# Down-projection weight preparation: the last row tile moved from VectorE to GpSimd, and the peak-squares pass rescheduled with a new scratch area

A Trainium2 kernel in raw Bass, reviewed for correctness before it was run.

## The reference

~~~python
import numpy as np
import jax
import jax.numpy as jnp
def _softmax(x, axis=-1):
    return jax.nn.softmax(x, axis=axis)
def _gelu(x):
    return jax.nn.gelu(x, approximate=True)
def _silu(x):
    return jax.nn.silu(x)
def _sigmoid(x):
    return jax.nn.sigmoid(x)
def _layernorm(x, axis=-1, eps=1e-05):
    m = jnp.mean(x, axis=axis, keepdims=True)
    v = jnp.var(x, axis=axis, keepdims=True)
    return (x - m) / jnp.sqrt(v + eps)
def _scatter_add(tgt, idx, src, axis=0):
    return tgt.at[idx].add(src)
def _segment_sum(src, seg, n):
    return jax.ops.segment_sum(src, seg, n)
kernel_name = 'mk_prb_d1_jaxref_r4_ab9545'
def setup_inputs(seed: int=0):
    np.random.seed(seed)
    _w = jnp.asarray
    def _L0_attn_setup():
        import jax, jax.numpy as jnp
        import numpy as np
        D_MODEL = 512
        D_STATE = 64
        D_CONV = 4
        EXPAND = 2
        HEADDIM = 64
        NGROUPS = 1
        CHUNK = 64
        D_INNER = D_MODEL * EXPAND
        NHEADS = D_INNER // HEADDIM
        D_IN_PROJ = 2 * D_INNER + 2 * NGROUPS * D_STATE + NHEADS
        BATCH, SEQLEN = (2, 1024)
        RMS_EPS = 1e-06
        def elu_plus_one(x):
            return jax.nn.elu(x) + 1.0
        def softplus(x):
            return jnp.where(x > 20, x, jnp.log1p(jnp.exp(x)))
        def causal_conv1d(x, w, b):
            Bsz, L, Dn = x.shape
            k = w.shape[0]
            xp = jnp.transpose(jnp.pad(x, ((0, 0), (k - 1, 0), (0, 0))), (0, 2, 1))
            kern = jnp.transpose(w, (1, 0))[:, None, :]
            y = jax.lax.conv_general_dilated(xp, kern, (1,), 'VALID', feature_group_count=Dn, dimension_numbers=('NCH', 'OIH', 'NCH'))
            return jnp.transpose(y, (0, 2, 1)) + b
        def ssd_chunked(q, k, v, a, chunk_size):
            Bsz, H, L, N = q.shape
            S = chunk_size
            C = L // S
            qc = q.reshape(Bsz, H, C, S, N)
            kc = k.reshape(Bsz, H, C, S, N)
            vc = v.reshape(Bsz, H, C, S, -1)
            la = jnp.log(a).reshape(Bsz, H, C, S)
            cs = jnp.cumsum(la, axis=-1)
            causal = jnp.tril(jnp.ones((S, S), bool))
            logdec = jnp.where(causal, cs[..., :, None] - cs[..., None, :], -jnp.inf)
            att = jnp.einsum('bhcsn,bhctn->bhcst', qc, kc) * jnp.exp(logdec)
            y_intra = jnp.einsum('bhcst,bhctp->bhcsp', att, vc)
            total = cs[..., -1]
            k_scaled = kc * jnp.exp(total[..., None, None] - cs[..., None])
            states = jnp.einsum('bhcsn,bhcsp->bhcnp', k_scaled, vc)
            d_t = jnp.moveaxis(jnp.exp(total), 2, 0)
            s_t = jnp.moveaxis(states, 2, 0)
            def step(h, inp):
                d, s = inp
                return (d[..., None, None] * h + s, h)
            _, h_prev = jax.lax.scan(step, jnp.zeros_like(s_t[0]), (d_t, s_t))
            h_prev = jnp.moveaxis(h_prev, 0, 2)
            y_inter = jnp.einsum('bhcsn,bhcnp->bhcsp', qc * jnp.exp(cs)[..., None], h_prev)
            return (y_intra + y_inter).reshape(Bsz, H, L, -1)
        key = jax.random.key(seed)
        k0, k1, k2, k3 = jax.random.split(key, 4)
        u = jax.random.normal(k0, (BATCH, SEQLEN, D_MODEL), jnp.float32)
        in_proj_w = jax.random.normal(k1, (D_MODEL, D_IN_PROJ), jnp.float32) / np.sqrt(D_MODEL)
        conv_weight = jax.random.normal(k2, (D_CONV, D_INNER), jnp.float32) / np.sqrt(D_CONV)
        conv_bias = jnp.zeros((D_INNER,), jnp.float32)
        A_log = jnp.log(jnp.linspace(1.0, 16.0, NHEADS)).astype(jnp.float32)
        dt_init = jnp.exp(jnp.linspace(np.log(0.001), np.log(0.1), NHEADS))
        dt_bias = (dt_init + jnp.log(-jnp.expm1(-dt_init))).astype(jnp.float32)
        D_param = jnp.ones((NHEADS,), jnp.float32)
        norm_scale = jnp.ones((D_INNER,), jnp.float32)
        out_proj_w = jax.random.normal(k3, (D_INNER, D_MODEL), jnp.float32) / np.sqrt(D_INNER)
        return dict(u=u, in_proj_w=in_proj_w, conv_weight=conv_weight, conv_bias=conv_bias, A_log=A_log, dt_bias=dt_bias, D_param=D_param, norm_scale=norm_scale, out_proj_w=out_proj_w)
    _L0_attn_in = _L0_attn_setup()
    def _L0_ffn_setup():
        import jax, jax.numpy as jnp
        import numpy as np
        HIDDEN = 512
        INTER = 2048
        SCALE = 64.0
        def fwht(x):
            orig_shape = x.shape
            n = orig_shape[-1]
            x = x.reshape(-1, n)
            h = 1
            while h < n:
                x = x.reshape(-1, n // (2 * h), 2, h)
                a, b = (x[:, :, 0, :], x[:, :, 1, :])
                x = jnp.stack([a + b, a - b], axis=2).reshape(-1, n)
                h *= 2
            return (x / jnp.sqrt(jnp.asarray(n, x.dtype))).reshape(orig_shape)
        key = jax.random.key(seed)
        ks = jax.random.split(key, 8)
        inp = jax.random.normal(ks[0], (4, 512, HIDDEN), dtype=jnp.float32)
        SU_ug = jnp.where(jax.random.bernoulli(ks[1], 0.5, (HIDDEN,)), 1.0, -1.0).astype(jnp.float32)
        SU_dp = jnp.where(jax.random.bernoulli(ks[2], 0.5, (INTER,)), 1.0, -1.0).astype(jnp.float32)
        Wscale_ug = jax.random.uniform(ks[3], (2 * INTER,), jnp.float32, 0.5, 1.5)
        Wscale_dp = jax.random.uniform(ks[4], (HIDDEN,), jnp.float32, 0.5, 1.5)
        W_up = jax.random.normal(ks[5], (INTER, HIDDEN), dtype=jnp.float32) * 0.02
        W_gate = jax.random.normal(ks[6], (INTER, HIDDEN), dtype=jnp.float32) * 0.02
        W_down = jax.random.normal(ks[7], (HIDDEN, INTER), dtype=jnp.float32) * 0.02
        return {'input': inp, 'SU_ug': SU_ug, 'SU_dp': SU_dp, 'Wscale_ug': Wscale_ug, 'Wscale_dp': Wscale_dp, 'W_up': W_up, 'W_gate': W_gate, 'W_down': W_down}
    _L0_ffn_in = _L0_ffn_setup()
    _d = {'L0_attn_u': _L0_attn_in['u'], 'L0_attn_in_proj_w': _L0_attn_in['in_proj_w'], 'L0_attn_conv_weight': _L0_attn_in['conv_weight'], 'L0_attn_conv_bias': _L0_attn_in['conv_bias'], 'L0_attn_A_log': _L0_attn_in['A_log'], 'L0_attn_dt_bias': _L0_attn_in['dt_bias'], 'L0_attn_D_param': _L0_attn_in['D_param'], 'L0_attn_norm_scale': _L0_attn_in['norm_scale'], 'L0_attn_out_proj_w': _L0_attn_in['out_proj_w'], 'L0_ffn_SU_ug': _L0_ffn_in['SU_ug'], 'L0_ffn_SU_dp': _L0_ffn_in['SU_dp'], 'L0_ffn_Wscale_ug': _L0_ffn_in['Wscale_ug'], 'L0_ffn_Wscale_dp': _L0_ffn_in['Wscale_dp'], 'L0_ffn_W_up': _L0_ffn_in['W_up'], 'L0_ffn_W_gate': _L0_ffn_in['W_gate'], 'L0_ffn_W_down': _L0_ffn_in['W_down']}
    _x0 = _d['L0_attn_u']
    _d['L0_attn_u'] = jax.random.normal(jax.random.fold_in(jax.random.key(seed), 1), (2, 2048, 512), dtype=_x0.dtype)
    del _x0
    return _d
def reference(L0_attn_u, L0_attn_in_proj_w, L0_attn_conv_weight, L0_attn_conv_bias, L0_attn_A_log, L0_attn_dt_bias, L0_attn_D_param, L0_attn_norm_scale, L0_attn_out_proj_w, L0_ffn_SU_ug, L0_ffn_SU_dp, L0_ffn_Wscale_ug, L0_ffn_Wscale_dp, L0_ffn_W_up, L0_ffn_W_gate, L0_ffn_W_down):
    def _L0_attn_ref(u, in_proj_w, conv_weight, conv_bias, A_log, dt_bias, D_param, norm_scale, out_proj_w):
        import jax, jax.numpy as jnp
        import numpy as np
        D_MODEL = 512
        D_STATE = 64
        D_CONV = 4
        EXPAND = 2
        HEADDIM = 64
        NGROUPS = 1
        CHUNK = 64
        D_INNER = D_MODEL * EXPAND
        NHEADS = D_INNER // HEADDIM
        D_IN_PROJ = 2 * D_INNER + 2 * NGROUPS * D_STATE + NHEADS
        BATCH, SEQLEN = (2, 1024)
        RMS_EPS = 1e-06
        def elu_plus_one(x):
            return jax.nn.elu(x) + 1.0
        def softplus(x):
            return jnp.where(x > 20, x, jnp.log1p(jnp.exp(x)))
        def causal_conv1d(x, w, b):
            Bsz, L, Dn = x.shape
            k = w.shape[0]
            xp = jnp.transpose(jnp.pad(x, ((0, 0), (k - 1, 0), (0, 0))), (0, 2, 1))
            kern = jnp.transpose(w, (1, 0))[:, None, :]
            y = jax.lax.conv_general_dilated(xp, kern, (1,), 'VALID', feature_group_count=Dn, dimension_numbers=('NCH', 'OIH', 'NCH'))
            return jnp.transpose(y, (0, 2, 1)) + b
        def ssd_chunked(q, k, v, a, chunk_size):
            Bsz, H, L, N = q.shape
            S = chunk_size
            C = L // S
            qc = q.reshape(Bsz, H, C, S, N)
            kc = k.reshape(Bsz, H, C, S, N)
            vc = v.reshape(Bsz, H, C, S, -1)
            la = jnp.log(a).reshape(Bsz, H, C, S)
            cs = jnp.cumsum(la, axis=-1)
            causal = jnp.tril(jnp.ones((S, S), bool))
            logdec = jnp.where(causal, cs[..., :, None] - cs[..., None, :], -jnp.inf)
            att = jnp.einsum('bhcsn,bhctn->bhcst', qc, kc) * jnp.exp(logdec)
            y_intra = jnp.einsum('bhcst,bhctp->bhcsp', att, vc)
            total = cs[..., -1]
            k_scaled = kc * jnp.exp(total[..., None, None] - cs[..., None])
            states = jnp.einsum('bhcsn,bhcsp->bhcnp', k_scaled, vc)
            d_t = jnp.moveaxis(jnp.exp(total), 2, 0)
            s_t = jnp.moveaxis(states, 2, 0)
            def step(h, inp):
                d, s = inp
                return (d[..., None, None] * h + s, h)
            _, h_prev = jax.lax.scan(step, jnp.zeros_like(s_t[0]), (d_t, s_t))
            h_prev = jnp.moveaxis(h_prev, 0, 2)
            y_inter = jnp.einsum('bhcsn,bhcnp->bhcsp', qc * jnp.exp(cs)[..., None], h_prev)
            return (y_intra + y_inter).reshape(Bsz, H, L, -1)
        Bsz, L, _ = u.shape
        zxBCdt = u @ in_proj_w
        splits = [D_INNER, 2 * D_INNER, 2 * D_INNER + NGROUPS * D_STATE, 2 * D_INNER + 2 * NGROUPS * D_STATE]
        z, x, B_proj, C_proj, dt_logits = jnp.split(zxBCdt, splits, axis=-1)
        x = jax.nn.silu(causal_conv1d(x, conv_weight, conv_bias))
        B_mat = elu_plus_one(B_proj.reshape(Bsz, L, NGROUPS, D_STATE))
        C_mat = elu_plus_one(C_proj.reshape(Bsz, L, NGROUPS, D_STATE))
        hpg = NHEADS // NGROUPS
        B_mat = jnp.repeat(B_mat, hpg, axis=2)
        C_mat = jnp.repeat(C_mat, hpg, axis=2)
        dt = softplus(dt_logits + dt_bias)
        a = jnp.exp(-dt * jnp.exp(A_log))
        x_heads = x.reshape(Bsz, L, NHEADS, HEADDIM)
        q = jnp.transpose(C_mat, (0, 2, 1, 3))
        k = jnp.transpose(B_mat, (0, 2, 1, 3))
        v = jnp.transpose(x_heads, (0, 2, 1, 3))
        a_t = jnp.transpose(a, (0, 2, 1))
        y = ssd_chunked(q, k, v, a_t, CHUNK)
        y = y + D_param[None, :, None, None] * v
        y = jnp.transpose(y, (0, 2, 1, 3)).reshape(Bsz, L, D_INNER)
        y = y * jax.lax.rsqrt(jnp.mean(y * y, axis=-1, keepdims=True) + RMS_EPS) * norm_scale
        y = y * jax.nn.silu(z)
        return y @ out_proj_w
    def _L0_ffn_ref(input, SU_ug, SU_dp, Wscale_ug, Wscale_dp, W_up, W_gate, W_down):
        import jax, jax.numpy as jnp
        import numpy as np
        HIDDEN = 512
        INTER = 2048
        SCALE = 64.0
        def fwht(x):
            orig_shape = x.shape
            n = orig_shape[-1]
            x = x.reshape(-1, n)
            h = 1
            while h < n:
                x = x.reshape(-1, n // (2 * h), 2, h)
                a, b = (x[:, :, 0, :], x[:, :, 1, :])
                x = jnp.stack([a + b, a - b], axis=2).reshape(-1, n)
                h *= 2
            return (x / jnp.sqrt(jnp.asarray(n, x.dtype))).reshape(orig_shape)
        n = SU_ug.shape[0]
        x = input.reshape(-1, n)
        x = fwht(x * SU_ug) / SCALE
        x_up = x @ W_up.T * (Wscale_ug[:INTER] * SCALE)
        x_gate = x @ W_gate.T * (Wscale_ug[INTER:] * SCALE)
        x = jax.nn.silu(x_gate) * x_up
        x = fwht(x * SU_dp) / SCALE
        x = x @ W_down.T * (Wscale_dp * SCALE)
        return x.reshape(input.shape)
    x = L0_attn_u
    xn = _layernorm(x, axis=-1)
    x = x + _L0_attn_ref(xn, L0_attn_in_proj_w, L0_attn_conv_weight, L0_attn_conv_bias, L0_attn_A_log, L0_attn_dt_bias, L0_attn_D_param, L0_attn_norm_scale, L0_attn_out_proj_w) + _L0_ffn_ref(xn, L0_ffn_SU_ug, L0_ffn_SU_dp, L0_ffn_Wscale_ug, L0_ffn_Wscale_dp, L0_ffn_W_up, L0_ffn_W_gate, L0_ffn_W_down)
    return x
_drawn_inputs = setup_inputs
def setup_inputs(seed=0):
    import zlib
    import numpy as np
    out = dict(_drawn_inputs(seed))
    spreads = {'L0_attn_conv_bias': (0.0, 0.1),
     'L0_attn_D_param': (1.0, 0.2),
     'L0_attn_norm_scale': (1.0, 0.2)}
    factors = {}
    for name, (base, spread) in spreads.items():
        noise = np.random.default_rng([zlib.crc32(name.encode()), seed]).standard_normal(out[name].shape)
        drawn = base * np.exp(spread * noise) if base else spread * noise
        out[name] = jnp.asarray(drawn.astype(out[name].dtype))
    for name, factor in factors.items():
        out[name] = (out[name] * factor).astype(out[name].dtype)
    return out
~~~

## The kernel before

This version passed the check below.

Parts that the change does not touch are left out, as marked.

~~~python
import concourse.bass as bass
from concourse import mybir
from contextlib import ExitStack
F32 = mybir.dt.float32
F16 = mybir.dt.float16
BF16 = mybir.dt.bfloat16
I32 = mybir.dt.int32
AX_X = mybir.AxisListType.X
ALU = mybir.AluOpType
ACT = mybir.ActivationFunctionType
P = 128
BATCH, SEQ, DM = 2, 2048, 512
DI, NS, NH, HD, TAPS = 1024, 64, 16, 64, 4
DPROJ = 2 * DI + 2 * NS + NH
FF = 2048
TB = 256
NT = TB // P
NBLK = SEQ // TB
NBLOCKS = BATCH * NBLK
KD = DM // P
CX = DI // P
KF = FF // P
BC0 = 2 * DI
NBC = 2 * NS + NH
LN_EPS, RMS_EPS = 1e-5, 1e-6
LA_MIN = -1000.0
RSQRT_SEED = float(0x5F3759DF - (1 << 22) + (1 << 30))
PEAK = 2.0 ** 15
XN_SCALE = 2.0 ** 11
H_SCALE = PEAK / DM
Y_SCALE = PEAK / 1024
H_UNDO = 0.5 * H_SCALE / (PEAK * XN_SCALE) ** 2
WI_GROUPS = [((0, DI), 0), ((DI, DI), 2), ((BC0, 2 * NS), 4), ((BC0 + 2 * NS, NH), 5)]
TIMELINE = """
bc xp0 cv0 elu xp1 cv1 sv0 xp2 F0 sv1 F1
qk vt0 cs cv2 xp3 G vt1 dq00 dq01 sv2
F2 D0 dec00 cv3
F3 D1 dec01 vt2 sv3
F4 D2 vt3 vw00 dq02 dq03 int00
F5 D3 itr00 dec02
F6 D4 dec03 vw01 int01 st00
F7 D5 itr01 st01 ssq0 dq10 dq11
F8 D6 dec10 z00
F9 D7 z01 dec11 vw10
F10 D8 int10 yt00 yt01
F11 D9 itr10 O0 st10 dq12 dq13
F12 D10 dec12 dec13 vw11 ln
F13 D11 int11 itr11 st11 ssq1
z10 F14 D12 z11
F15 D13 xt0 xt1 yt10 D14 yt11 D15 O1 fin
""".split()
PREPARATION = {-1: "sq0 ba0 bb0", 0: "nq0", 1: "nb0", 2: "nq1", 3: "nb1 nq2", 4: "nb2 nq3", 5: "nb3 nq4", 6: "nb4 nq5", 7: "nb5 ws wi0",
               8: "wi1", 10: "wi2", 12: "dsc3 wi3", 15: "dsq0", 16: "dsq1", 17: "dsq2", 18: "dsq3",
               20: "dx0", 21: "dx1", 24: "dx2", 25: "dx3", 28: "pk",
               33: "wo0", 34: "wo1", 35: "wo2", 36: "wo3", 37: "wo4", 38: "wo5", 39: "wo6", 40: "wo7"}
RING_READER = {"bc": "dve", "xp": "act", "qk": "act", "cs": "act", "G": "dve", "vt": "act", "dec": "act",
               "int": "dve", "itr": "dve", "st": "dve", "z": "dve", "yt": "dve", "xt": "dve"}
BANKS = 4
def kind(step):
    return step.rstrip("0123456789")
def index(step):
    return [int(c) for c in step[len(kind(step)):]]
RING = [s for s in TIMELINE if kind(s) in RING_READER]
NR = len(RING)
NR_ACT = sum(RING_READER[kind(s)] == "act" for s in RING)
NR_DVE = NR - NR_ACT
def filled(step):
    return RING.index(step) + 1
def emptied(step):
    who = RING_READER[kind(step)]
    return sum(RING_READER[kind(s)] == who for s in RING[:RING.index(step) + 1])
def before(step):
# ... lines 73 to 76 left out
def program(nc, u, in_w, conv_w, conv_b, a_log, dt_bias, d_param, norm_scale, out_w,
# ... lines 78 to 83 left out
    GR = FF // DM
    ctx = ExitStack()
    with ctx:
        def sem(name):
            return ctx.enter_context(nc.semaphore(name))
        def sb(name, shape, dt=F32):
            return ctx.enter_context(nc.sbuf_tensor(name, shape, dt))
        banks = [ctx.enter_context(nc.psum_tensor(f"bank{n}", [P, 512], F32)) for n in range(8)]
        wi = sb("wi", [P, KD, 2, DPROJ], F16)
        wug = sb("wug", [P, KD, 2, 2 * FF], F16)
        wd = sb("wd", [P, KF, 2, DM], F16)
        wo = sb("wo", [P, CX, 2, DM], F16)
        conv = sb("conv", [P, (TAPS + 1) * CX])
        row3 = sb("row3", [P, 3, NH])
        ident = sb("ident", [P, P])
        upto = sb("upto", [P, P])
        after = sb("after", [P, P])
        ones = sb("ones", [P, P])
        upto16 = sb("upto16", [P, P], F16)
        after16 = sb("after16", [P, P], F16)
        gate_scale = sb("gate_scale", [P, KF])
        scal = sb("scal", [P, 5])
        S_BC, S_DT, S_Z, S_Y, S_OUT = (scal[:, n:n + 1] for n in range(5))
        WS_UG, WS_DP, SU_UG, SU_DP, NORM, CONVW, CONVB = 0, 32, 36, 40, 56, 64, 96
        vec_loaded, bcast_loaded, wi_loaded, wo_loaded, wo_early = (sem(n) for n in ("vec_loaded", "bcast_loaded", "wi_loaded", "wo_loaded", "wo_early"))
        down_loaded = [sem("down_loaded0"), sem("down_loaded1")]
        consts_made, cols_filled, cols_ready = sem("consts_made"), sem("cols_filled"), sem("cols_ready")
        had_ready, negexp_ready = sem("had_ready"), sem("negexp_ready")
        nat_loaded, nat_squared, half_done, mixed_whole, mixed_done, mixed_used = (sem(n) for n in ("nat_loaded", "nat_squared", "half_done", "mixed_whole", "mixed_done", "mixed_used"))
        wt_filled, wt_copied, hw_filled, hw_high, hw_stored = (sem(n) for n in ("wt_filled", "wt_copied", "hw_filled", "hw_high", "hw_stored"))
        piece_squared, piece_summed, norms_filled, norms_taken = (sem(n) for n in ("piece_squared", "piece_summed", "norms_filled", "norms_taken"))
        wi_scales, wi_high, wi_split, down_squared, down_scaled, down_mixed, down_last = (sem(n) for n in ("wi_scales", "wi_high", "wi_split", "down_squared", "down_scaled", "down_mixed", "down_last"))
        peaks_ready, peaks_turned, peaks_diag, peaks_filled, all_scales, wo_high = (sem(n) for n in ("peaks_ready", "peaks_turned", "peaks_diag", "peaks_filled", "all_scales", "wo_high"))
        prepared = sem("prepared")
        with ExitStack() as prep:
            def tmp(name, shape, dt=F32):
                return prep.enter_context(nc.sbuf_tensor(name, shape, dt))
            big = tmp("big", [P, 4 * FF])
            down_nat = big[:, :].rearrange("p (t k) -> p t k", t=4)
            pair = tmp("pair", [P, 2, 4, DM])
            wo_nat = pair[:, :, :, :].rearrange("p s t n -> p (s t) n")
            wo32 = wo[:, :, :, :].rearrange("p a s n -> p (a s n)").bitcast(F32).rearrange("p (s t n) -> p s t n", s=2, t=4)
            nat, half = pair[:, 0, :, :], pair[:, 1, :, :]
            mixed = [wo32[:, n, :, :] for n in range(2)]
            down_mix = wd[:, :, :, :].rearrange("p a s n -> p (a s n)").bitcast(F32).rearrange("p (t k) -> p t k", t=4)
            zx_nat = [[wug[:, a, s, FF:2 * FF].bitcast(F32) for s in range(2)] for a in range(KD)]
            bc_nat = tmp("bc_nat", [P, KD, NBC])
            wi_flat = wi[:, :, :, :].rearrange("p a s n -> p (a s n)")
            wo_first = wi_flat[:, 0:2 * CX * DM].bitcast(F32).rearrange("p (a n) -> p a n", a=CX)
            square = [wi_flat[:, (2 * CX + n) * DM:(2 * CX + n + 1) * DM].bitcast(BF16) for n in range(8)]
            wt = [tmp(f"wt{n}", [P, 512]) for n in range(2)]
            hi0, hi1, hi2 = (wt[0][:, n * P:(n + 1) * P].bitcast(I32) for n in range(3))
# ... lines 136 to 141 left out
            pw = tmp("pw", [P, 32])
            nat_scale = tmp("nat_scale", [P, 36])
            gu = tmp("gu", [P, KF])
            cmax = tmp("cmax", [P, 7])
# ... lines 146 to 151 left out
            UG_UNITS = 2 * GR * KD
            UNITS = UG_UNITS + KF
            def down_stage(stage):
                return (down_nat, down_mix) if stage % 2 == 0 else (down_mix, down_nat)
            def wi_src(a, col, w):
                if col >= BC0:
                    return bc_nat[:, a, col - BC0:col - BC0 + w]
                return zx_nat[a][col // DI][:, col % DI:col % DI + w]
            NORM_BLOCKS = [[(wo_first[:, a, :], cols[:, NORM + a:NORM + a + 1]) for a in range(CX)]]
            NORM_BLOCKS += [[(wi_src(a, c, w), 1.0) for a in range(KD)]
                            for c, w in [(c, 512) for c in range(0, BC0, 512)] + [(BC0, NBC)]]
            PIECE = [sum(len(b) for b in NORM_BLOCKS[:n]) for n in range(len(NORM_BLOCKS) + 1)]
            ACT_SCALES = GR
            steps = {n: [] for n in range(-1, UNITS)}
            for n, what in PREPARATION.items():
                steps[n] += what.split()
            for g in range(1, 2 * GR):
# ... lines 169 to 172 left out
            ORDER = steps[-1] + ["T0"]
            for n in range(UNITS):
                ORDER += ([f"T{n + 1}"] if n + 1 < UNITS else []) + [f"H{n}"] + steps[n]
            def parse(step):
                k = kind(step)
# ... lines 178 to 180 left out
            def _(sp):
                def load_group(g):
                    sp.dma_start(nat, (up_v[g] if g < GR else gate_v[g - GR])).then_inc(nat_loaded, 16)
                for at, rows, src in ((WS_UG, 32, ws_ug), (WS_DP, 4, ws_dp), (SU_UG, 4, su_ug), (SU_DP, 16, su_dp), (NORM, 8, norm_scale), (CONVB, 8, conv_b)):
                    sp.dma_start(vec[at:at + rows, :], src.rearrange("(r p) -> r p", p=P)).then_inc(vec_loaded, 16)
# ... lines 186 to 189 left out
                for g in range(1, 2 * GR):
# ... lines 191 to 193 left out
                    if g == 1:
                        in_v = in_w.rearrange("(a p) n -> p a n", p=P)
                        for s in range(2):
                            sp.dma_start(wug[:, :, s, FF:2 * FF].bitcast(F32), in_v[:, :, s * DI:(s + 1) * DI]).then_inc(wi_loaded, 16)
                        sp.dma_start(bc_nat[:, :, :], in_v[:, :, BC0:DPROJ]).then_inc(wi_loaded, 16)
                    if g in (2, 3):
                        t = 2 * (g - 2)
                        sp.dma_start(down_nat[:, t:t + 2, :], down_v[:, t:t + 2, :]).then_inc(down_loaded[g - 2], 16)
                sp.wait_ge(nat_squared, 2 * GR)
                sp.wait_ge(mixed_whole, 2 * GR)
                sp.dma_start(wo_nat, out_w.rearrange("(a p) n -> p a n", p=P)).then_inc(wo_loaded, 16)
                sp.sem_inc(prepared, 1)
            @block.gpsimd
            def _(pool):
                pool.memset(ones[:, :], 1.0)
                pool.memset(ones16[:, :], 1.0)
                pool.memset(ident[:, :], 0.0)
                pool.iota(hi0, [[0, P]], base=0, channel_multiplier=1)
                pool.iota(hi1, [[1, P]], base=0, channel_multiplier=0).then_inc(consts_made, 1)
                pool.wait_ge(consts_made, 1)
                pool.affine_select(out=ident[:, :], in_=ident[:, :], compare_op=ALU.not_equal, fill=1.0,
                                   base=0, pattern=[[-1, P]], channel_multiplier=1)
                pool.affine_select(out=upto[:, :], in_=ones[:, :], compare_op=ALU.is_ge, fill=0.0,
                                   base=0, pattern=[[1, P]], channel_multiplier=-1)
                pool.affine_select(out=after[:, :], in_=ones[:, :], compare_op=ALU.is_gt, fill=0.0,
                                   base=0, pattern=[[-1, P]], channel_multiplier=1).then_inc(consts_made, 1)
                pool.wait_ge(consts_made, 2)
                pool.tensor_copy(upto16[:, :], upto[:, :])
                pool.tensor_copy(after16[:, :], after[:, :]).then_inc(consts_made, 1)
                pool.wait_ge(cols_ready, 1)
                for t in range(KD - 1):
                    pool.wait_ge(down_loaded[t // 2], 16)
                    pool.tensor_scalar(down_nat[:, t, :], down_nat[:, t, :], nat_scale[:, 32 + t:33 + t], None, ALU.mult).then_inc(down_scaled, 1)
                pool.wait_ge(down_scaled, KD - 1)
                for stage in range(4):
                    if stage:
                        pool.wait_ge(down_mixed, stage)
                    if stage == 1:
                        pool.wait_ge(down_squared, KD - 1)
                    a, b = down_stage(stage)
                    va, vb = (x[:, 0:KD - 1, :].rearrange("p t (m c w) -> p (t m) c w", c=2, w=P << stage) for x in (a, b))
                    pool.tensor_tensor(vb[:, :, 0, :], va[:, :, 0, :], va[:, :, 1, :], ALU.add)
                    pool.tensor_tensor(vb[:, :, 1, :], va[:, :, 0, :], va[:, :, 1, :], ALU.subtract).then_inc(down_mixed, 1)
                pool.sem_inc(prepared, 1)
            @block.scalar
            def _(act):
                act.dma_start(nat, up_v[0]).then_inc(nat_loaded, 16)
                act.wait_ge(cols_filled, 1)
                nc.scalar.activation(cols[:, 0:104], banks[6][:, 0:104], ACT.Copy)
                nc.scalar.activation(row3[:, 0, :], banks[6][:, 128:128 + NH], ACT.Copy)
                nc.scalar.activation(row3[:, 1, :], banks[6][:, 128 + NH:128 + 2 * NH], ACT.Exp)
                nc.scalar.activation(row3[:, 2, :], banks[6][:, 128 + 2 * NH:128 + 3 * NH], ACT.Copy).then_inc(negexp_ready, 1)
                act.wait_ge(cols_ready, 1)
                for step in ORDER:
                    k, n = parse(step)
                    if k == "sq":
                        act.drain()
                        act.wait_ge(nat_loaded, 16 * (n + 1))
                        if n >= GR:
                            act.wait_ge(norms_taken, 6)
                        for t in range(4):
                            if n < GR:
                                dump = wug[:, t, 0, n * 512:(n + 1) * 512].bitcast(BF16)
                            else:
                                dump = banks[6 + t % 2][:, :]
                                if t == 2:
                                    act.drain()
                            ins = nc.scalar.activation(dump, nat[:, t, :], ACT.Square,
                                                       scale=cols[:, 4 * n + t:4 * n + t + 1], accum_out=nsq[:, 4 * n + t:4 * n + t + 1])
                        ins.then_inc(nat_squared, 1)
                    elif k == "sc":
                        act.wait_ge(mixed_whole, n + 1)
                        for t in range(4):
                            ins = nc.scalar.activation(mixed[n % 2][:, t, :], mixed[n % 2][:, t, :], ACT.Copy, scale=nat_scale[:, 4 * n + t:4 * n + t + 1])
                        ins.then_inc(mixed_done, 1)
                    elif k == "nq":
# ... lines 270 to 273 left out
                        for m, (src, scale) in enumerate(NORM_BLOCKS[n], PIECE[n]):
                            if m >= 8:
                                act.wait_ge(piece_summed, m - 7)
                            nc.scalar.activation(square[m % 8][:, 0:src.shape[-1]], src, ACT.Square, scale=scale).then_inc(piece_squared, 1)
                    elif k == "T":
                        act.wait_ge(wt_filled, n + 1)
# ... lines 280 to 282 left out
                    elif k == "H":
                        act.wait_ge(hw_filled, n + 1)
                        g, a = divmod(n, KD)
                        if n < UG_UNITS:
                            if n == GR * KD:
                                act.wait_ge(wi_split, 1)
                            dst, sc = wug[:, a, 0, g * 512:(g + 1) * 512], cols[:, SU_UG + a:SU_UG + a + 1]
                        else:
                            a = n - UG_UNITS
                            dst, sc = wd[:, a, 0, :], down_store[:, a:a + 1]
                        nc.scalar.activation(dst, banks[2 + n % 4][:, :], ACT.Copy, scale=sc).then_inc(hw_high, 1)
                    elif k == "wi":
                        act.wait_ge(wi_scales, 1)
                        for (c, w), s in WI_GROUPS:
                            ins = nc.scalar.activation(wi[:, n, 0, c:c + w], wi_src(n, c, w), ACT.Copy, scale=glob[:, s:s + 1])
                        ins.then_inc(wi_high, 1)
                    elif k == "dsq":
                        act.drain()
                        if n < KD - 1:
                            act.wait_ge(down_scaled, n + 1)
                        else:
                            act.wait_ge(down_last, 1)
                        act.wait_ge(wi_split, 1)
                        nc.scalar.activation(wug[:, KD - 1, 0, FF:2 * FF].bitcast(BF16), down_nat[:, n, :], ACT.Square,
                                             scale=float(FF) ** 0.5, accum_out=nsq[:, 32 + n:33 + n]).then_inc(down_squared, 1)
                    elif k == "pk":
                        act.wait_ge(all_scales, 1)
                    elif k == "wo":
                        act.wait_ge(wo_loaded, 16)
                        act.wait_ge(mixed_used, 2 * GR)
                        nc.scalar.activation(wo[:, n, 0, :], wo_nat[:, n, :], ACT.Copy, scale=wo_store[:, n:n + 1]).then_inc(wo_high, 1)
                act.drain().then_inc(prepared, 1)
            @block.vector
            def _(dve):
                dve.wait_ge(consts_made, 1)
                nc.vector.tensor_tensor(hi2, hi0, hi1, ALU.bitwise_and)
                dve.drain()
                for s in (4, 2, 1):
                    nc.vector.tensor_scalar(hi0, hi2, s, None, ALU.logical_shift_right)
                    dve.drain()
                    nc.vector.tensor_tensor(hi2, hi0, hi2, ALU.bitwise_xor)
                    dve.drain()
                nc.vector.tensor_scalar(hi0, hi2, 1, None, ALU.bitwise_and)
                dve.drain()
                nc.vector.tensor_scalar(had[:, :], hi0, -2.0, 1.0, ALU.mult, ALU.add).then_inc(had_ready, 1)
                def power_above(sq, out):
                    s, o = sq.bitcast(I32), out.bitcast(I32)
                    nc.vector.tensor_scalar(o, s, 23, None, ALU.logical_shift_right)
                    dve.drain()
                    nc.vector.tensor_scalar(o, o, 129.0, None, ALU.add)
                    dve.drain()
                    nc.vector.tensor_scalar(o, o, 1, 23, ALU.logical_shift_right, ALU.logical_shift_left)
                    dve.drain()
                def inverse_power(x, out):
                    nc.vector.tensor_scalar(out.bitcast(I32), x.bitcast(I32), -1.0, float(254 << 23), ALU.mult, ALU.add)
                    dve.drain()
                def butterfly(src, dst, w):
                    vs = src.rearrange("p t (m c w) -> p (t m) c w", c=2, w=w)
                    vd = dst.rearrange("p t (m c w) -> p (t m) c w", c=2, w=w)
                    nc.vector.tensor_tensor(vd[:, :, 0, :], vs[:, :, 0, :], vs[:, :, 1, :], ALU.add)
                    return nc.vector.tensor_tensor(vd[:, :, 1, :], vs[:, :, 0, :], vs[:, :, 1, :], ALU.subtract)
                def peaks():
                    dve.wait_ge(down_squared, 4)
                    nc.vector.tensor_tensor(gu[:, :], pw[:, 0:KF], pw[:, KF:2 * KF], ALU.mult)
                    dve.drain()
                    nc.vector.reduce_max(peak[:, 0:1], gu[:, :], AX_X)
                    nc.vector.reduce_max(peak[:, 1:2], nsq[:, 32:36], AX_X).then_inc(peaks_ready, 1)
                    nc.vector.tensor_scalar(gate_scale[:, :], pw[:, KF:2 * KF], 0.5 * undo, None, ALU.mult)
                    dve.wait_ge(peaks_turned, 1)
                    nc.vector.reduce_max(peak2[:, 0:1], banks[6][0:2, 0:P], AX_X)
                    dve.drain()
                    nc.vector.tensor_scalar(peak2[:, 1:3], ident[0:2, 0:2], peak2[:, 0:1], None, ALU.mult).then_inc(peaks_diag, 1)
                    dve.wait_ge(peaks_filled, 1)
                    nc.vector.tensor_copy(glob[:, 8:10], banks[7][:, 0:2])
# ... lines 357 to 361 left out
                    dve.drain()
                    nc.vector.tensor_scalar(glob[:, 10:11], glob[:, 10:11], 1.0 / (H_SCALE * PEAK), None, ALU.mult)
                    nc.vector.tensor_scalar(glob[:, 11:12], glob[:, 11:12], 1.0 / (Y_SCALE * PEAK), None, ALU.mult)
                    dve.drain()
                    nc.vector.tensor_tensor(S_OUT, glob[:, 10:11], glob[:, 11:12], ALU.max)
                    dve.drain()
                    inverse_power(S_OUT, glob[:, 12:13])
                    inverse_power(cpw[:, 0:1], glob[:, 13:14])
                    nc.vector.tensor_scalar(glob[:, 14:15], glob[:, 12:13], 1.0 / H_SCALE, None, ALU.mult)
                    nc.vector.scalar_tensor_tensor(glob[:, 15:16], cpw[:, 0:1], 1.0 / Y_SCALE, glob[:, 12:13], ALU.mult, ALU.mult)
                    nc.vector.scalar_tensor_tensor(S_Y, glob[:, 13:14], Y_SCALE, S_Z, ALU.mult, ALU.mult)
                    dve.drain()
                    nc.vector.scalar_tensor_tensor(down_store[:, :], gu[:, :], glob[:, 14:15], cols[:, SU_DP:SU_DP + KF], ALU.mult, ALU.mult)
                    nc.vector.tensor_scalar(wo_store[:, :], cols[:, NORM:NORM + CX], glob[:, 15:16], None, ALU.mult).then_inc(all_scales, 1)
                    dve.wait_ge(all_scales, 1)
                undo = 1.0 / (PEAK * XN_SCALE)
                for step in ORDER:
                    k, n = parse(step)
                    if k == "ba":
                        dve.wait_ge(nat_loaded, 16 * (n + 1))
                        butterfly(nat, half, P).then_inc(half_done, 1)
                        if n == 0:
                            dve.wait_ge(negexp_ready, 1)
                            nc.vector.tensor_scalar(row3[:, 1, :], row3[:, 1, :], -1.0, None, ALU.mult)
                            nc.vector.tensor_scalar(conv[:, :], cols[:, CONVW:CONVW + (TAPS + 1) * CX], 0.5, None, ALU.mult)
                            nc.vector.tensor_scalar(nat_scale[:, 32:36], cols[:, WS_DP:WS_DP + 4], float(FF) ** -0.5, None, ALU.mult).then_inc(cols_ready, 1)
                    elif k == "bb":
                        dve.wait_ge(nat_squared, n + 1)
                        c = slice(4 * n, 4 * n + 4)
                        power_above(nsq[:, c], pw[:, c])
                        if n >= 2:
                            dve.wait_ge(mixed_used, n - 1)
                        butterfly(half, mixed[n % 2], 2 * P)
                        inverse_power(pw[:, c], nat_scale[:, c])
                        nc.vector.scalar_tensor_tensor(nat_scale[:, c], nat_scale[:, c], PEAK * float(DM) ** -0.5, cols[:, c], ALU.mult, ALU.mult)
                        dve.drain().then_inc(mixed_whole, 1)
                        if n < ACT_SCALES:
                            for t in range(4):
                                ins = nc.vector.tensor_scalar(mixed[n % 2][:, t, :], mixed[n % 2][:, t, :], nat_scale[:, 4 * n + t:4 * n + t + 1], None, ALU.mult)
                            ins.then_inc(mixed_done, 1)
                    elif k == "H":
                        dve.wait_ge(hw_high, n + 1)
                        g, a = divmod(n, KD)
                        if n < UG_UNITS:
                            dst, sc = wug[:, a, :, g * 512:(g + 1) * 512], cols[:, SU_UG + a:SU_UG + a + 1]
                        else:
                            a = n - UG_UNITS
                            dst, sc = wd[:, a, :, :], down_store[:, a:a + 1]
                        nc.vector.scalar_tensor_tensor(dst[:, 1, :], banks[2 + n % 4][:, :], sc, dst[:, 0, :], ALU.mult, ALU.subtract).then_inc(hw_stored, 1)
                    elif k == "nb":
                        dve.wait_ge(norms_filled, n + 1)
                        o = banks[6 + n % 2]
                        if n == 5:
                            nc.vector.reduce_max(cmax[:, 4:5], o[:, 0:2 * NS], AX_X)
                            ins = nc.vector.reduce_max(cmax[:, 5:6], o[:, 2 * NS:NBC], AX_X)
                        else:
                            col = 6 if n == 0 else n - 1
                            ins = nc.vector.reduce_max(cmax[:, col:col + 1], o[:, :], AX_X)
                        ins.then_inc(norms_taken, 1)
                    elif k == "ws":
                        dve.drain()
                        nc.vector.tensor_tensor(cmax[:, 0:1], cmax[:, 0:1], cmax[:, 1:2], ALU.max)
                        nc.vector.tensor_tensor(cmax[:, 2:3], cmax[:, 2:3], cmax[:, 3:4], ALU.max)
                        dve.drain()
                        power_above(cmax[:, 0:6], cpw[:, 0:6])
                        inverse_power(cpw[:, 0:6], glob[:, 0:6])
                        nc.vector.tensor_scalar(glob[:, 0:6], glob[:, 0:6], PEAK, None, ALU.mult).then_inc(wi_scales, 1)
                        nc.vector.tensor_scalar(S_BC, cpw[:, 4:5], undo, None, ALU.mult)
                        nc.vector.tensor_scalar(S_DT, cpw[:, 5:6], undo, None, ALU.mult)
                        nc.vector.tensor_scalar(S_Z, cpw[:, 0:1], 0.5 * undo, None, ALU.mult)
                        nc.vector.tensor_scalar(glob[:, 6:7], cpw[:, 2:3], undo, None, ALU.mult)
                        dve.drain()
                        nc.vector.tensor_scalar(conv[:, 0:TAPS * CX], conv[:, 0:TAPS * CX], glob[:, 6:7], None, ALU.mult)
                    elif k == "wi":
                        dve.wait_ge(wi_high, n + 1)
                        for (c, w), s in WI_GROUPS:
                            ins = nc.vector.scalar_tensor_tensor(wi[:, n, 1, c:c + w], wi_src(n, c, w), glob[:, s:s + 1], wi[:, n, 0, c:c + w],
                                                                 ALU.mult, ALU.subtract)
                        if n == KD - 1:
                            ins.then_inc(wi_split, 1)
                            dve.wait_ge(wi_split, 1)
                    elif k == "dsc":
                        dve.wait_ge(down_loaded[n // 2], 16)
                        nc.vector.tensor_scalar(down_nat[:, n, :], down_nat[:, n, :], nat_scale[:, 32 + n:33 + n], None, ALU.mult).then_inc(down_last, 1)
                    elif k == "dx":
                        dve.drain()
                        if n == 1:
                            dve.wait_ge(down_squared, KD)
                        a, b = down_stage(n)
                        butterfly(a[:, KD - 1:KD, :], b[:, KD - 1:KD, :], P << n).then_inc(down_last, 1)
                    elif k == "pk":
                        peaks()
                    elif k == "wo":
                        dve.wait_ge(wo_high, n + 1)
                        nc.vector.scalar_tensor_tensor(wo[:, n, 1, :], wo_nat[:, n, :], wo_store[:, n:n + 1], wo[:, n, 0, :], ALU.mult, ALU.subtract)
                dve.drain().then_inc(prepared, 1)
            @block.tensor
            def _(pe):
                pe.wait_ge(consts_made, 2)
                pe.wait_ge(vec_loaded, 7 * 16)
                nc.tensor.transpose(banks[6][:, 0:104], vec[:, :], ident[0:104, 0:104])
                pe.wait_ge(bcast_loaded, 3 * 16)
                nc.tensor.matmul(banks[6][:, 128:128 + 3 * NH], ones[0:1, :], brow[0:1, :], start=True, stop=True).then_inc(cols_filled, 1)
                pe.wait_ge(had_ready, 1)
                pe.wait_ge(negexp_ready, 1)
                for step in ORDER:
                    k, n = parse(step)
                    if k == "nb":
                        if n >= 2:
                            pe.wait_ge(norms_taken, n - 1)
                        for m, (src, _) in enumerate(NORM_BLOCKS[n], PIECE[n]):
                            pe.wait_ge(piece_squared, m + 1)
                            w = src.shape[-1]
                            nc.tensor.matmul(banks[6 + n % 2][:, 0:w], ones16[:, :], square[m % 8][:, 0:w],
                                             start=m == PIECE[n], stop=m == PIECE[n + 1] - 1).then_inc(piece_summed, 1)
                        pe.wait_ge(piece_summed, PIECE[n + 1])
                        pe.sem_inc(norms_filled, 1)
                    elif k == "T":
                        g, a = divmod(n, KD)
                        if n < UG_UNITS:
                            if a == 0:
                                pe.wait_ge(mixed_done, g + 1)
                            src = mixed[g % 2]
                        else:
                            a = n - UG_UNITS
                            pe.wait_ge(down_mixed, 4)
                            pe.wait_ge(down_last, 5)
                            src = down_nat
                        if n >= 2:
                            pe.wait_ge(wt_copied, n - 1)
                        for t in range(4):
                            ins = nc.tensor.transpose(banks[n % 2][:, t * P:(t + 1) * P], src[:, t, a * P:(a + 1) * P], ident[:, :])
                        ins.then_inc(wt_filled, 1)
                        if n < UG_UNITS and a == KD - 1:
                            pe.wait_ge(wt_filled, n + 1)
                            pe.sem_inc(mixed_used, 1)
                    elif k == "H":
                        pe.wait_ge(wt_copied, n + 1)
                        if n >= 4:
                            pe.wait_ge(hw_stored, n - 3)
                        nc.tensor.matmul(banks[2 + n % 4][:, :], had[:, :], wt[n % 2][:, :], start=True, stop=True).then_inc(hw_filled, 1)
                    elif k == "pk":
                        pe.wait_ge(peaks_ready, 1)
                        pe.wait_ge(norms_taken, 6)
                        nc.tensor.transpose(banks[6][0:2, 0:P], peak[:, :], ident[:, :]).then_inc(peaks_turned, 1)
# ... lines 507 to 511 left out
        rs = sb("rs", [P, 4, NT])
        xnT = sb("xnT", [P, KD, 2, TB], F16)
        xc = [sb(f"xc{n}", [P, 2, TAPS - 1 + TB]) for n in range(2)]
        halo = sb("halo", [P, CX, TAPS - 1])
# ... lines 516 to 534 left out
        M = [Mx[:, n, :, :] for n in range(2)]
# ... lines 536 to 546 left out
        acc = banks[6:8]
        ring_filled, act_emptied, dve_emptied = sem("ring_filled"), sem("act_emptied"), sem("dve_emptied")
        ug_filled, h_ready, h_used = sem("ug_filled"), sem("h_ready"), sem("h_used")
        acc_filled, acc_emptied = sem("acc_filled"), sem("acc_emptied")
        tanh_gate, tanh_conv, tanh_z = sem("tanh_gate"), sem("tanh_conv"), sem("tanh_z")
        raw_ready, exps_done, ln_done, kq_ready = sem("raw_ready"), sem("exps_done"), sem("ln_done"), sem("kq_ready")
        conv_done, vT_ready, dr_ready, M_ready = sem("conv_done"), sem("vT_ready"), sem("dr_ready"), sem("M_ready")
        state_ready, vw_ready, y_ready, ssq_ready, yg_ready = (sem(n) for n in ("state_ready", "vw_ready", "y_ready", "ssq_ready", "yg_ready"))
        xn_ready, out_ready = sem("xn_ready"), sem("out_ready")
        h_whole, h_high, xn_high, y_high = sem("h_whole"), sem("h_high"), sem("xn_high"), sem("y_high")
        x_loaded, res_loaded, out_stored = sem("x_loaded"), sem("res_loaded"), sem("out_stored")
        def position(step):
            return ring[RING.index(step) % BANKS]
# ... lines 560 to 579 left out
        def _(pe):
# ... lines 581 to 584 left out
            def bank(i, s):
                prior, ago = before(s)
                reader, count = (act_emptied, NR_ACT) if RING_READER[kind(prior)] == "act" else (dve_emptied, NR_DVE)
                pe.wait_ge(reader, (i + 1 - ago) * count + emptied(prior))
                return position(s)
            def transpose_x(i, s):
                j, = index(s)
                pe.wait_ge(xn_ready, (i + 1) * NT + j + 1)
                o = bank(i, s)
                for a in range(KD):
                    ins = nc.tensor.transpose(o[:, a * P:(a + 1) * P], xin[:, j, a * P:(a + 1) * P], ident[:, :])
                ins.then_inc(ring_filled, 1)
# ... lines 597 to 602 left out
            def body(i):
                for s in TIMELINE:
                    k, at = kind(s), index(s)
                    if k == "bc":
                        pe.wait_ge(dve_emptied, i * NR_DVE + emptied("xt1"))
                        o = bank(i, s)
                        for j in range(NT):
                            ins = products(o[:, j * NBC:(j + 1) * NBC],
                                           [pq for a in range(KD) for pq in three(lambda u: xnT[:, a, u, j * P:(j + 1) * P], lambda u: wi[:, a, u, BC0:DPROJ])])
                        ins.then_inc(ring_filled, 1)
                    elif k == "xp":
# ... lines 614 to 717 left out
        def _(act):
# ... lines 719 to 727 left out
            def body(i):
# ... lines 729 to 731 left out
                for s in TIMELINE:
# ... lines 733 to 777 left out
                    elif k == "ssq":
                        act.drain()
                        act.wait_ge(y_ready, (i + 1) * 4 + 2 * at[0] + 2)
                        act.wait_ge(yg_ready, (i + 1) * 4 + 2 * at[0])
                        nc.scalar.activation(junk[:, :], v[:, at[0], :], ACT.Square, accum_out=ssq[:, at[0]:at[0] + 1]).then_inc(ssq_ready, 1)
                    elif k == "z":
                        act.drain()
# ... lines 785 to 834 left out
        def _(dve):
# ... lines 836 to 866 left out
            def body(i):
# ... lines 868 to 870 left out
                for s in TIMELINE:
# ... lines 872 to 895 left out
                    elif k == "cv":
                        n = at[0]
                        dve.wait_ge(act_emptied, (i + 1) * NR_ACT + emptied(f"xp{n}"))
                        dve.wait_ge(ring_filled, (i + 1) * NR + (0 if n < 2 else filled(f"vt{n - 2}")))
                        x = xc[n % 2]
                        nc.vector.tensor_copy(x[:, :, 0:TAPS - 1], halo[:, 2 * n:2 * n + 2, :])
# ... lines 902 to 1009 left out
_INS = ["u", "in_proj_w", "conv_weight", "conv_bias", "A_log", "dt_bias", "D_param", "norm_scale", "out_proj_w"]
_FFN = ["SU_ug", "SU_dp", "Wscale_ug", "Wscale_dp", "W_up", "W_gate", "W_down"]
def kernel(**inputs):
# ... lines 1013 to 1018 left out
    for name in [f"L0_attn_{n}" for n in _INS] + [f"L0_ffn_{n}" for n in _FFN]:
        a = _np.ascontiguousarray(inputs[name])
        arrays[f"in_{name}_dram"] = a
        args.append(nc.dram_tensor(f"in_{name}_dram", a.shape, _mybir.dt.from_np(a.dtype), kind="ExternalInput").ap())
    shape = inputs["L0_attn_u"].shape
    out = nc.dram_tensor("out_0_dram", shape, _mybir.dt.float32, kind="ExternalOutput").ap()
# ... lines 1025 to 1028 left out
~~~

## The change

The preparation phase scales the down weight and mixes it with a four-stage butterfly. GpSimd handled three of the four row tiles and VectorE the last; now GpSimd handles all four, so VectorE loses the `dsc` and `dx` steps and the semaphore `down_last` goes away. ScalarE takes the row sums of squares (`dsq`) earlier, at steps 8 to 11, so that GpSimd is not held at stage 1. The discarded squares go to the not yet written fourth slab of `wi` instead of `wug`, which removes the wait on `wi_split`, and the `wi` steps move to 8, 10, 12 and 14.

~~~diff
--- before.py
+++ after.py
@@ -48,11 +48,10 @@
 F13 D11 int11 itr11 st11 ssq1
 z10 F14 D12 z11
 F15 D13 xt0 xt1 yt10 D14 yt11 D15 O1 fin
 """.split()
-PREPARATION = {-1: "sq0 ba0 bb0", 0: "nq0", 1: "nb0", 2: "nq1", 3: "nb1 nq2", 4: "nb2 nq3", 5: "nb3 nq4", 6: "nb4 nq5", 7: "nb5 ws wi0",
-               8: "wi1", 10: "wi2", 12: "dsc3 wi3", 15: "dsq0", 16: "dsq1", 17: "dsq2", 18: "dsq3",
-               20: "dx0", 21: "dx1", 24: "dx2", 25: "dx3", 28: "pk",
+PREPARATION = {-1: "sq0 ba0 bb0", 0: "nq0", 1: "nb0", 2: "nq1", 3: "nb1 nq2", 4: "nb2 nq3", 5: "nb3 nq4", 6: "nb4 nq5", 7: "nb5 ws",
+               8: "dsq0 wi0", 9: "dsq1", 10: "dsq2 wi1", 11: "dsq3", 12: "wi2", 14: "wi3", 28: "pk",
                33: "wo0", 34: "wo1", 35: "wo2", 36: "wo3", 37: "wo4", 38: "wo5", 39: "wo6", 40: "wo7"}
 RING_READER = {"bc": "dve", "xp": "act", "qk": "act", "cs": "act", "G": "dve", "vt": "act", "dec": "act",
                "int": "dve", "itr": "dve", "st": "dve", "z": "dve", "yt": "dve", "xt": "dve"}
 BANKS = 4
@@ -111,9 +110,9 @@
         had_ready, negexp_ready = sem("had_ready"), sem("negexp_ready")
         nat_loaded, nat_squared, half_done, mixed_whole, mixed_done, mixed_used = (sem(n) for n in ("nat_loaded", "nat_squared", "half_done", "mixed_whole", "mixed_done", "mixed_used"))
         wt_filled, wt_copied, hw_filled, hw_high, hw_stored = (sem(n) for n in ("wt_filled", "wt_copied", "hw_filled", "hw_high", "hw_stored"))
         piece_squared, piece_summed, norms_filled, norms_taken = (sem(n) for n in ("piece_squared", "piece_summed", "norms_filled", "norms_taken"))
-        wi_scales, wi_high, wi_split, down_squared, down_scaled, down_mixed, down_last = (sem(n) for n in ("wi_scales", "wi_high", "wi_split", "down_squared", "down_scaled", "down_mixed", "down_last"))
+        wi_scales, wi_high, wi_split, down_squared, down_scaled, down_mixed = (sem(n) for n in ("wi_scales", "wi_high", "wi_split", "down_squared", "down_scaled", "down_mixed"))
         peaks_ready, peaks_turned, peaks_diag, peaks_filled, all_scales, wo_high = (sem(n) for n in ("peaks_ready", "peaks_turned", "peaks_diag", "peaks_filled", "all_scales", "wo_high"))
         prepared = sem("prepared")
         with ExitStack() as prep:
             def tmp(name, shape, dt=F32):
@@ -220,19 +219,19 @@
                 pool.wait_ge(consts_made, 2)
                 pool.tensor_copy(upto16[:, :], upto[:, :])
                 pool.tensor_copy(after16[:, :], after[:, :]).then_inc(consts_made, 1)
                 pool.wait_ge(cols_ready, 1)
-                for t in range(KD - 1):
+                for t in range(KD):
                     pool.wait_ge(down_loaded[t // 2], 16)
                     pool.tensor_scalar(down_nat[:, t, :], down_nat[:, t, :], nat_scale[:, 32 + t:33 + t], None, ALU.mult).then_inc(down_scaled, 1)
-                pool.wait_ge(down_scaled, KD - 1)
+                pool.wait_ge(down_scaled, KD)
                 for stage in range(4):
                     if stage:
                         pool.wait_ge(down_mixed, stage)
                     if stage == 1:
-                        pool.wait_ge(down_squared, KD - 1)
+                        pool.wait_ge(down_squared, KD)
                     a, b = down_stage(stage)
-                    va, vb = (x[:, 0:KD - 1, :].rearrange("p t (m c w) -> p (t m) c w", c=2, w=P << stage) for x in (a, b))
+                    va, vb = (x.rearrange("p t (m c w) -> p (t m) c w", c=2, w=P << stage) for x in (a, b))
                     pool.tensor_tensor(vb[:, :, 0, :], va[:, :, 0, :], va[:, :, 1, :], ALU.add)
                     pool.tensor_tensor(vb[:, :, 1, :], va[:, :, 0, :], va[:, :, 1, :], ALU.subtract).then_inc(down_mixed, 1)
                 pool.sem_inc(prepared, 1)
             @block.scalar
@@ -297,14 +296,10 @@
                             ins = nc.scalar.activation(wi[:, n, 0, c:c + w], wi_src(n, c, w), ACT.Copy, scale=glob[:, s:s + 1])
                         ins.then_inc(wi_high, 1)
                     elif k == "dsq":
                         act.drain()
-                        if n < KD - 1:
-                            act.wait_ge(down_scaled, n + 1)
-                        else:
-                            act.wait_ge(down_last, 1)
-                        act.wait_ge(wi_split, 1)
-                        nc.scalar.activation(wug[:, KD - 1, 0, FF:2 * FF].bitcast(BF16), down_nat[:, n, :], ACT.Square,
+                        act.wait_ge(down_scaled, n + 1)
+                        nc.scalar.activation(wi_flat[:, (KD - 1) * 2 * DPROJ:(KD - 1) * 2 * DPROJ + FF].bitcast(BF16), down_nat[:, n, :], ACT.Square,
                                              scale=float(FF) ** 0.5, accum_out=nsq[:, 32 + n:33 + n]).then_inc(down_squared, 1)
                     elif k == "pk":
                         act.wait_ge(all_scales, 1)
                     elif k == "wo":
@@ -439,17 +434,8 @@
                                                                  ALU.mult, ALU.subtract)
                         if n == KD - 1:
                             ins.then_inc(wi_split, 1)
                             dve.wait_ge(wi_split, 1)
-                    elif k == "dsc":
-                        dve.wait_ge(down_loaded[n // 2], 16)
-                        nc.vector.tensor_scalar(down_nat[:, n, :], down_nat[:, n, :], nat_scale[:, 32 + n:33 + n], None, ALU.mult).then_inc(down_last, 1)
-                    elif k == "dx":
-                        dve.drain()
-                        if n == 1:
-                            dve.wait_ge(down_squared, KD)
-                        a, b = down_stage(n)
-                        butterfly(a[:, KD - 1:KD, :], b[:, KD - 1:KD, :], P << n).then_inc(down_last, 1)
                     elif k == "pk":
                         peaks()
                     elif k == "wo":
                         dve.wait_ge(wo_high, n + 1)
@@ -484,9 +470,8 @@
                             src = mixed[g % 2]
                         else:
                             a = n - UG_UNITS
                             pe.wait_ge(down_mixed, 4)
-                            pe.wait_ge(down_last, 5)
                             src = down_nat
                         if n >= 2:
                             pe.wait_ge(wt_copied, n - 1)
                         for t in range(4):
~~~

## The check

The check is the build for the chip, then a run in the instruction-level simulator with its race detector on. The run must end, and the outputs must be finite and agree with the reference within bounds. The ways it can end:

A. it passes
B. a data race: two accesses to the same memory (SBUF, PSUM or DRAM) that nothing orders, a PSUM bank conflict among them
C. a semaphore race: a wait that different increments can meet, or an increment or clear that is not ordered with a wait and can change what the wait sees
D. deadlock or hang: instructions wait on each other for ever, whether the build finds the cycle, the simulator stops, or the run times out
E. NaN or inf turns up in an output or on the way
F. wrong values: finite, but they differ from the reference by more than the check allows
G. a read of memory that was never written or still holds another tile's data, or an access out of bounds
H. the build refuses the kernel: no space, an operand or instruction that the hardware rules do not allow, or a check of the builder such as low-precision accumulation
I. the chip stops the program with an error

## The review, before the run

**Scratch for the squares (highest risk).**
- The dump is `wi_flat[:, (KD - 1) * 2 * DPROJ:... + FF]`. With DPROJ = 2192 it covers elements 13152 to 15200.
- `wo_first` covers 0 to 8192. The eight `square` buffers cover 8192 to 12288. `wi0` to `wi2` write 0 to 13152. None of them overlaps the dump.
- The dump lies inside `wi[:, 3, 0, :]` (13152 to 15344). The low plane that VectorE writes starts at 15344.
- F16 to BF16 is a same-size bitcast. The dump is 2048 wide, as is `down_nat[:, n, :]`.

**Dump, then `wi3` on ScalarE.**
- Both write the same bytes from one engine. The four `dsq` steps each begin with `act.drain()`, so they are ordered among themselves. `wi3` has no drain of its own.
- A semaphore chain covers it. `dsq3` is in step 11, and the T13 copy on ScalarE follows in iteration 12 and raises `wt_copied`. PE H13 waits `wt_copied` for 14 and raises `hw_filled`. ScalarE H13 waits `hw_filled` for 14 in iteration 13. `wi3` comes in iteration 14.
- `wi3` rewrites all 2192 columns before VectorE reads them behind `wi_high`.

**`down_nat`.**
- SP loads two halves, each with 16 increments. GpSimd waits `down_loaded[t // 2]` and scales t = 0 to 3, giving four increments of `down_scaled`.
- ScalarE waits n + 1, at most 4, and GpSimd waits KD = 4.
- Stage 0 only reads `down_nat`, as `dsq` does. Stage 1 overwrites it after `down_squared` reaches 4, so no square reads mixed data.
- Stage 3 ends in `down_nat`. PE waits `down_mixed` for 4, and there are exactly four increments. With row 3 now on GpSimd, dropping `down_last` leaves no writer uncovered.

**`down_mix` (aliases `wd`).** GpSimd's last read is in stage 3. ScalarE H32 writes `wd` only after PE T32, which waits for `down_mixed` 4, and then `hw_filled`.

**Deadlock.**
- `dsq0` needs the first half load, and `dsq2` the second. Those loads are issued in SP's trips g = 2 and g = 3, whose guarding lines are not shown. They should need nothing later than `ba2` and `sq2`.
- `sq2` must already precede T8 on ScalarE, because T8 needs `mixed_done` 3. That puts it before step 10.
- GpSimd's other needs are `cols_ready` (in `ba0`) and `dsq3` (step 11). No visible wait points forward in `ORDER`.
- H16 waits `wi_split`, raised at step 14 on VectorE, which is still earlier.

**Moved `wi` steps.** `wi_scales` comes from `ws` in step 7. The raw weights in `wug[..., FF:2 * FF]` survive until H16 on ScalarE, which waits `wi_split`. VectorE waits `wi_split` on itself as well. The old dump there is gone, so dropping that wait from `dsq` is sound.

**Removed drains on VectorE.** `bb` has its own drains and `peaks()` waits `down_squared` for 4. The `pw` columns it reads are drained in `bb7`. No visible hazard leaned on the `dx` drains.

**Shapes.** `(t m)` merges for four rows, since the row stride 2048 equals m · 2w. Widths 128, 256, 512 and 1024 give operands from [P, 32, 128] to [P, 4, 1024]. All operands are SBUF fp32, which GpSimd may touch; the Trainium skill's GPSIMD page has each core on its own 16 partitions, and nothing here crosses them.

**Numerics.** The scale and the fp32 add and subtract are the same. Squares are stored as bf16, which has ample range, and `accum_out` still fills `nsq[:, 32:36]`.

**Leftovers.** Every shown use of `down_last`, `dsc` and `dx` is removed. `PREPARATION` has no duplicate keys and all four `dsq` and `wi` steps.

The place that deserves the least trust is the scratch inside `wi`: its ordering against `wi3` is indirect, and some temporaries are declared in lines not shown. The chain above closes the visible part.

Chances: A 88%, B 5%, C 1%, D 2%, E 0.5%, F 1.5%, G 0.5%, H 1%, I 0.5%.

Forecast: A

## The result

The version passed the check.

## Which parts matter

Each of these was run through the same check:

- the change without its part at lines 115 to 115 (from `wi_scales, wi_high, wi_split, down_squared, down_scaled, down_mixed, d`) of the kernel before: passed the check

## Why

The version passed the check. The one run with a part left out restored the old declaration line and so kept the semaphore `down_last`. It passed too, which shows only that the unused semaphore does no harm here. The reasons below come from the code; the variants named are not run.

**Scratch inside `wi`.**
- The dump starts at 3 * 2 * 2192 = 13152 and ends at 15200. `wo_first` ends at 8192, the eight `square` buffers end at 12288, and `wi0` to `wi2` end at 13152.
- The dump therefore touches only the high plane of slab 3, which runs to 15344.
- `wi3` stands in step 14 and rewrites every column of that plane. VectorE reads it only behind `dve.wait_ge(wi_high, n + 1)`.
- Between `dsq3` in step 11 and `wi3`, ScalarE passes T13 and H13. H13 waits `hw_filled` for 14, and PE raises that only after `pe.wait_ge(wt_copied, n + 1)`. The increment of `wt_copied` lies in lines left out.

**The wait that had to go.**
- The old `dsq` held `act.wait_ge(wi_split, 1)`. In the new code order, `dsq0` is in step 8 and `wi3` in step 14 on the same engine.
- Had the wait stayed, ScalarE would stop at `dsq0` for an increment that VectorE makes after the fourth `wi_high`. ScalarE itself raises that one in step 14. That is a deadlock.
- Had the wait gone but the dump stayed in `wug[:, KD - 1, 0, FF:2 * FF]`, the squares would have covered raw weights that `wi_src` still reads for slab 3.
- New place, new step and removed wait therefore belong together.

**`down_nat` between ScalarE and GpSimd.**
- GpSimd raises `down_scaled` once for each of four rows. `act.wait_ge(down_scaled, n + 1)` asks for 1 to 4.
- Stage 0 only reads `down_nat`, as the squares do. Stage 1 writes it, and stands behind `pool.wait_ge(down_squared, KD)`.
- Had the count stayed at KD - 1, stage 1 could overwrite row 3 while `dsq3` reads it. That would be a race, with a wrong row sum possible.

**The handover to TensorE.**
- Rows 0 to 3 all come out of GpSimd's four stages, each raising `down_mixed` once, so `pe.wait_ge(down_mixed, 4)` covers them.
- The old `down_last` reached 5 from one `dsc` and four `dx`. With those steps gone nothing raises it, and a `pe.wait_ge(down_last, 5)` left in place would never be met.
- `wd` shares bytes with `down_mix`. Its first H write comes after T32, hence after GpSimd's stage 3 read.

**Scales and sums.**
- `nat_scale[:, 32:36]` is written by the instruction that raises `cols_ready`, on which GpSimd waits. This covers the added row 3.
- `peaks()` waits `down_squared` for 4 before reading `nsq[:, 32:36]`.

**Forward waits.** `dsq2` needs the second half of the down weight, which SP loads in trip g = 3. ScalarE must have passed `sq2` before T8, since T8 needs the third `mixed_done`. T8 stands in iteration 7, ahead of step 10. SP's own waits in that trip are left out.

The evidence does not show how much slack the `dsq3` to `wi3` order has, nor whether the new schedule is faster.

## On a chip

The pass does not show the time on a chip. The Trainium skill's GPSIMD page gives GpSimd about twice VectorE's time on two-input elementwise work and says the two share SBUF interfaces, so moving the fourth row could lengthen the butterfly; this was not measured. That nothing crosses cores rests on the same page, with each core on its own 16 partitions, and on the code, whose butterflies stay within a partition.

## The review in hindsight

The review was right. What decided it was putting numbers on the scratch, 13152 to 15200 against 8192, 12288 and 13152, and then following T13, `wt_copied`, H13 and `hw_filled` to order `dsq3` before `wi3`. The counts of `down_scaled`, `down_squared` and `down_mixed` at four closed the other risk.

One point is thin. It says that "dropping that wait from `dsq` is sound". The code shows more: with `dsq0` in step 8 and `wi3` in step 14, a kept wait on `wi_split` would have locked ScalarE against itself through VectorE. The review checked that no visible wait points forward, which covers the version at hand, but it did not say that the move of the steps forces the removal. A reader checking a half-applied form of this change would need that.

## What to carry to other kernels

When a step moves earlier in a schedule shared by several engines, list each wait it carries and check that the increment still comes earlier in the order. A scratch area that was free at the old time must be checked again at the new one, in bytes or in elements of one dtype, against every alias of the same buffer. When one engine takes over all the rows, every count that was one short for the split has to be raised, and each wait on the other engine's old semaphore has to be replaced by one that the new writer meets, or dropped where another wait is shown to cover it.
